# A change to a kernel

A Trainium2 kernel in Tile for eight cores. Each change is traced through the code before it is run; then its result is given, and at the end why.

## The inputs

From the reference program:

~~~python
kernel_name = 'mk_flamingo_gated_d1_seqx_r4_69a3da'
~~~

The reference program's inputs, by name, type and shape, before any split over the cores:

~~~text
x: bfloat16 [8, 256, 1024]
ctx_4096: bfloat16 [8, 256, 1024]
g_xattn: bfloat16 [1]
g_ffn: bfloat16 [1]
L0_xattn_Wt: bfloat16 [256, 256]
L0_xattn_Wp: bfloat16 [256, 256]
L0_xattn_Wg: bfloat16 [256, 256]
L0_xattn_Wz: bfloat16 [256, 32]
L0_xattn_gn_w: bfloat16 [256]
L0_xattn_gn_b: bfloat16 [256]
L0_ffn_A_w: bfloat16 [512, 1024]
L0_ffn_B_w: bfloat16 [1024, 512]
L0_ffn_Wq_w: bfloat16 [16, 1024]
L0_ffn_keys: bfloat16 [64, 16]
~~~

## The kernel

This version passes the check below. Parts that the changes do not touch are left out, as marked.

~~~python
import concourse.bass as bass
from concourse import mybir
from concourse.libnrt import PhysicalAddress, get_dma_mask_from_physical, logical_to_physical_core_id
FP32 = mybir.dt.float32
BF16 = mybir.dt.bfloat16
ACT = mybir.ActivationFunctionType
ALU = mybir.AluOpType
ET = mybir.EngineType
# ... lines 9 to 34 stand in the diff
        "x": (AX, None, None),
        "ctx_4096": (AX, None, None),
        "L0_ffn_A_w": (AX, None),
        "L0_ffn_B_w": (AX, None),
    }
def kernel(tc, ins, outs):
    nc = tc.nc
    out = outs[0]
    x_d = ins["x"][0]
    c_d = ins["ctx_4096"][0]
    v, s, g, te = nc.vector, nc.scalar, nc.gpsimd, nc.tensor
    HS = [slice(0, H), slice(H, D)]
    with tc.sbuf_pool(name="cst", bufs=1) as cp, tc.psum_pool(name="pa", bufs=7) as pa, tc.psum_pool(
        name="pw", bufs=1
    ) as pw:
        def ps(name, dt=FP32):
            return pa.tile([P, 512 if dt == FP32 else 1024], dt, name=name, tag="a")
        def sb(name, shape, dt=FP32):
            return cp.tile(shape, dt, name=name)
        def flat(t):
            return t.rearrange("p a b -> p (a b)")
        x_s = sb("x_s", [P, 2, D], BF16)
        c_s = sb("c_s", [P, 2, D], BF16)
        wt_n = sb("wt_n", [P, 2, C], BF16)
        wz_n = sb("wz_n", [P, 2, 32], BF16)
        wp_n = sb("wp_n", [P, 2, C], BF16)
        wg_n = sb("wg_n", [P, 2, C], BF16)
        a_n = sb("a_n", [80, D], BF16)
        amn = sb("amn", [80, 1])
        amb = sb("amb", [80, P], BF16)
        b_n = sb("b_n", [P, N], BF16)
# ... lines 66 to 73 stand in the diff
        wu = sb("wu", [P, H], BF16)
        ident = sb("ident", [P, P], BF16)
        identf = sb("identf", [P, P])
        grp = sb("grp", [P, P])
        dum = sb("dum", [P, 2])
# ... lines 79 to 94 stand in the diff
            g.memset(identf[:], 0.0)
            g.affine_select(out=identf[:], in_=identf[:], compare_op=ALU.not_equal, fill=1.0, base=0,
                            pattern=[[-1, P]], channel_multiplier=1)
            g.tensor_copy(out=ident[:], in_=identf[:])
            with nc.allow_non_contiguous_dma(reason="tiny"):
                g.dma_start(out=gts[:, 0:1], in_=ins["g_xattn"][:].partition_broadcast(P))
# ... lines 101 to 106 stand in the diff
            v.memset(keys_n[:, 0:64], 0.0)
            v.memset(grp[:], 0.0)
            for i in range(4):
                v.memset(grp[32 * i : 32 * i + 32, 32 * i : 32 * i + 32], 1.0 / 32.0)
            v.memset(cT[:, :, C : C + 1], 0.25)
            tiles = {}
            ops = {}
            def op(f):
                ops[f.__name__] = f
                return f
            def ev(name, dst, src):
                (s.copy if name in ON_ACT else v.tensor_copy)(out=dst, in_=src)
            def rpow(dst, src):
                g.tensor_tensor(out=dst, in0=src, in1=mhalf[:, 0 : dst.shape[1]], op=ALU.pow)
            def new(name, dt=FP32):
                tiles[name] = ps(name, dt)
                return tiles[name]
            def transp(name, n, src, rows=P, width=P):
                pt = new(name, BF16)
                for j in range(n):
                    te.transpose(pt[:, j * width : j * width + width], src(j), ident[0:width, 0:width])
                return pt
            def oct(pt):
                return pt[:].rearrange("p (a b) -> p a b", a=8)
            warm_t = pw.tile([P, H], FP32, name="warm_t", tag="w")
            def fill(n):
                for i in range(n):
                    te.matmul(warm_t[:], lhsT=wu[:, 0:P], rhs=wu[:], start=True, stop=True)
            def small(name, shape, dt=FP32):
                if name not in tiles:
                    tiles[name] = sb(name, shape, dt)
                return tiles[name]
            x1 = sb("x1", [P, 2, D], BF16)
# ... lines 140 to 155 stand in the diff
            def wzt():
                transp("wzt", 2, lambda j: wzb[:, j, :])
            @op
            def wzte():
                s.activation(out=flat(wzT[:]), in_=tiles["wzt"][:, 0:256], func=ACT.Copy, scale=32.0)
            @op
            def wc():
                pt = new("wc")
                for ct in range(2):
                    for ot in range(2):
                        te.matmul(pt[:, ct * C + ot * P : ct * C + ot * P + P],
                                  lhsT=wt_n[:, ot, ct * P : ct * P + P], rhs=wzT[:, ot, :], start=True, stop=True)
            @op
            def wce():
                ev("wce", flat(wcT_[:]), tiles["wc"][:])
            @op
            def wpp():
                transp("wpp", 4, lambda j: wp_n[:, j % 2, (j // 2) * P : (j // 2) * P + P])
            @op
            def wpTe():
                ev("wpTe", flat(wpT_[:]), tiles["wpp"][:, 0:512])
            @op
            def asum():
                if "asum" in ON_ACT:
                    s.activation(out=flat(x1[:])[0:80, 0:D], in_=a_n[:], func=ACT.Copy, scale=1.0 / D, accum_out=amn[:])
                else:
                    v.tensor_scalar(out=flat(x1[:])[0:80, 0:D], in0=a_n[:], scalar1=1.0 / D, scalar2=0.0, op0=ALU.mult,
                                    op1=ALU.add, accum_out=amn[:])
            @op
            def ac():
                v.tensor_scalar(out=amb[:], in0=wu[0:80, 0:P], scalar1=amn[:], scalar2=None, op0=ALU.subtract)
            @op
            def aS():
                pt = new("aS")
                for j in range(8):
                    te.matmul(pt[:, j * 64 : j * 64 + 64], lhsT=a_n[0:64, j * P : j * P + P], rhs=ident[0:64, 0:64],
                              start=True, stop=False)
                    te.matmul(pt[:, j * 64 : j * 64 + 64], lhsT=amb[0:64, :], rhs=ident[0:64, 0:64], start=False,
# ... lines 194 to 200 stand in the diff
                te.transpose(pt[0:80, 0:E], keys_n[:], ident[0:E, 0:E])
            @op
# ... lines 203 to 247 stand in the diff
                cc.wait_inc(cc.sems[-2], 16, acquire=[a_r[:]])
            @op
            def bS():
                transp("bS", 4, lambda j: b_n[:, j * P : j * P + P])
            @op
            def bSe():
                ev("bSe", flat(b_m[:]), tiles["bS"][:, 0:512])
            @op
            def bc3():
                cc.remote_dma_broadcast_einops(b_r[:].rearrange("p r a b -> p r (a b)"), flat(b_m[:]),
                                               remote_sem=cc.sems[-1], repeat="R p f -> S p R f")
                cc.wait_inc(cc.sems[-1], 16, acquire=[b_r[:]])
            def wcT(ct, t):
                return wcT_[:, ct, t * P : t * P + P]
            def wpT(ct, t):
                return wpT_[:, ct, t * P : t * P + P]
            wgT = sb("wgT", [P, 2, C], BF16)
            @op
            def wgp():
                transp("wgp", 4, lambda j: wg_n[:, j % 2, (j // 2) * P : (j // 2) * P + P])
            @op
            def wgTe():
                ev("wgTe", flat(wgT[:]), tiles["wgp"][:, 0:512])
            tg = sb("tg", [P, 2])
# ... lines 272 to 275 left out
            rx = sb("rx", [P, 2])
# ... lines 277 to 281 left out
            def tgop():
                s.activation(out=tg[:], in_=gts[:], func=ACT.Tanh)
            @op
            def S():
                pt = new("S")
                for t in range(2):
                    for dt in range(8):
                        te.matmul(pt[:, t : t + 1], lhsT=cT[:, dt, t * P : t * P + P], rhs=cT[:, dt, C : C + 1],
                                  start=(dt == 0), stop=(dt == 7))
            @op
            def Sse():
                v.tensor_scalar(out=cmn[:], in0=tiles["S"][:, 0:2], scalar1=4.0 / D, scalar2=None, op0=ALU.mult)
                v.tensor_copy(out=Ss[:], in_=tiles["S"][:, 0:2])
            @op
            def SSg():
                g.tensor_copy(out=SS[:, :, 0], in_=Ss[:])
                g.tensor_tensor(out=SS[:, :, 1], in0=Ss[:], in1=SS[:, :, 0], op=ALU.subtract)
            @op
# ... lines 300 to 313 stand in the diff
            @op
            def summ():
                pt = new("G")
                for k in range(2):
                    for t in range(2):
                        for ct in range(2):
                            te.matmul(pt[:, 4 * k + 2 * t : 4 * k + 2 * t + 2],
                                      lhsT=wcT(ct, t) if k else wgT[:, ct, t * P : t * P + P],
                                      rhs=SS[:, ct, :], start=(ct == 0), stop=(ct == 1))
            @op
            def suma():
                v.tensor_copy(out=flat(Gs[:]), in_=tiles["G"][:, 0:8])
            @op
            def sumb():
                v.tensor_tensor(out=G1[:], in0=Gs[:, :, 0], in1=Gs[:, :, 1], op=ALU.add)
            @op
            def sumc():
                v.tensor_scalar(out=ust[:, :, 0], in0=G1[:, 2:4], scalar1=4.0 / D, scalar2=None, op0=ALU.mult)
            at = sb("at", [P, 2])
            na = sb("na", [P, 2])
            junk = sb("junk", [P, C], BF16)
            gwh = sb("gwh", [P, 2])
            rc0 = sb("rc0", [P, 2])
            dmu = sb("dmu", [P, 2])
            sc = sb("sc", [P, 2])
            ck = sb("ck", [P, 2])
            @op
            def gates():
# ... lines 342 to 344 left out
            def gates2():
                v.tensor_scalar(out=rc0[:], in0=gnwb[:, 1, :], scalar1=tg[:, 0:1], scalar2=None, op0=ALU.mult)
                v.tensor_scalar(out=tf[:], in0=tg[:, 1:2], scalar1=2.0, scalar2=None, op0=ALU.mult)
            sq = sb("sq", [P, D], BF16)
            var = sb("var", [P, 2, 2])
            vsum = sb("vsum", [P, 2])
            r2 = sb("r2", [P, 2])
            def per_tile(t):
                tsl = slice(t * P, t * P + P)
                T = str(t)
                x1T = sb("x1T" + T, [P, 8, P], BF16)
                zg = sb("zg" + T, [P, N], BF16)
                zT = sb("zT" + T, [P, 4, P], BF16)
                y = sb("y" + T, [P, D], BF16)
                tiles["y" + T] = y
# ... lines 360 to 366 stand in the diff
                rs = sb("rs" + T, [P, 1])
                m8 = sb("m8" + T, [P, 16])
# ... lines 369 to 374 stand in the diff
                def o(name):
                    def deco(fn):
                        ops[name] = fn
                        return fn
                    return deco
                @o("xTp" + T)
                def _():
                    transp("xTp" + T, 8, lambda j: x_s[:, t, j * P : j * P + P])
                @o("cTp" + T)
                def _():
                    transp("cTp" + T, 8, lambda j: c_s[:, t, j * P : j * P + P])
                def half_ops(h):
                    k = T + str(h)
                    d4 = slice(4 * h, 4 * h + 4)
                    def quad(pt):
                        return pt[:, HS[h]].rearrange("p (a b) -> p a b", a=4)
                    @o("xT" + k + "e")
                    def _():
                        ev("xT" + k + "e", xT[:, d4, tsl], quad(tiles["xTp" + T]))
                    @o("cT" + k + "e")
                    def _():
                        ev("cT" + k + "e", cT[:, d4, tsl], quad(tiles["cTp" + T]))
                    @o("M" + k)
                    def _():
                        pt = new("M" + T) if h == 0 else tiles["M" + T]
                        for dt in range(4 * h, 4 * h + 4):
                            te.matmul(pt[:, 0 : C + 1], lhsT=xT[:, dt, tsl], rhs=cT[:, dt, :], start=(dt == 0),
                                      stop=(dt == 7))
# ... lines 403 to 405 left out
                def _():
                    for h in range(2):
                        v.bn_stats(out=xbn[:, t, 6 * h : 6 * h + 6], in_=x_s[:, t, HS[h]])
                @o("ag" + T)
                def _():
                    v.bn_aggr(out=xmv[:, t, :], in_=xbn[:, t, :])
                    v.tensor_scalar(out=xve[:, t : t + 1], in0=xmv[:, t, 1:2], scalar1=1e-5, scalar2=None,
                                    op0=ALU.add)
                @o("rx" + T)
                def _():
                    rpow(rx[:, t : t + 1], xve[:, t : t + 1])
                def h_ops(h):
                    @o("hc" + T + str(h))
                    def _():
                        hch, ch, xh = hc[:, t, HS[h]], c_s[:, t, HS[h]], x_s[:, t, HS[h]]
                        if "hc" + T + str(h) in ON_POOL:
                            g.tensor_tensor(out=hch, in0=ch, in1=tg[:, 0:1].to_broadcast([P, H]), op=ALU.mult)
                            g.tensor_tensor(out=hch, in0=hch, in1=xh, op=ALU.add)
                        else:
                            v.scalar_tensor_tensor(out=hch, in0=ch, scalar=tg[:, 0:1], in1=xh, op0=ALU.mult,
                                                   op1=ALU.add)
                h_ops(0)
                h_ops(1)
                @o("mh" + T)
                def _():
                    src = tiles["M" + T][:, 0 : C + 1]
                    if "mh" + T in ON_ACT:
                        s.activation(out=mh[:, t, :], in_=src, func=ACT.Identity, scale=rx[:, t : t + 1])
                    else:
                        v.tensor_scalar(out=mh[:, t, :], in0=src, scalar1=rx[:, t : t + 1], scalar2=None,
                                        op0=ALU.mult)
                def u_ops(h):
                    k = T + str(h)
                    @o("u" + k)
                    def _():
                        pt = new("u" + k)
                        for ct in range(2):
                            te.matmul(pt[:], lhsT=wcT(ct, t), rhs=c_s[:, ct, HS[h]], start=(ct == 0), stop=(ct == 1))
                    @o("usq" + k)
# ... lines 445 to 502 stand in the diff
                                           op0=ALU.mult, op1=ALU.mult, accum_out=at[:, t : t + 1])
                @o("na" + T)
                def _():
                    v.scalar_tensor_tensor(out=na[:, t : t + 1], in0=tiles["T1" + T][:, C : C + 1],
                                           scalar=G1[:, t : t + 1], in1=at[:, t : t + 1], op0=ALU.mult,
                                           op1=ALU.subtract)
                @o("gu" + T)
                def _():
                    pt = new("gp" + T)
                    te.matmul(pt[:, 0:3], lhsT=grp[:], rhs=ust[:, t, :], start=True, stop=True)
                @o("gva" + T)
                def _():
                    v.tensor_scalar(out=gjk[:], in0=tiles["gp" + T][:, 1:3], scalar1=1.0, scalar2=0.0, op0=ALU.mult,
                                    op1=ALU.add, accum_out=gus[:, 1:2])
                @o("gvb" + T)
                def _():
                    v.tensor_copy(out=gus[:, 0:1], in_=tiles["gp" + T][:, 0:1])
                @o("gvc" + T)
                def _():
                    v.scalar_tensor_tensor(out=gvr[:], in0=gus[:, 0:1], scalar=gus[:, 0:1], in1=gus[:, 1:2],
                                           op0=ALU.mult, op1=ALU.subtract)
                @o("gvd" + T)
                def _():
# ... lines 526 to 534 stand in the diff
                @o("sab" + T)
                def _():
                    v.tensor_tensor(out=aw[:], in0=ga_(), in1=gwh[:, t : t + 1], op=ALU.mult)
                @o("sac" + T)
                def _():
                    v.tensor_scalar(out=av[:], in0=av[:], scalar1=ga_(), scalar2=1e-5, op0=ALU.mult, op1=ALU.add)
                @o("rs" + T)
                def _():
                    rpow(rs[:], av[:])
                @o("sb" + T)
                def _():
                    v.tensor_tensor(out=sc[:, t : t + 1], in0=aw[:], in1=rs[:], op=ALU.mult)
                @o("rwa" + T)
                def _():
                    v.tensor_scalar(out=dmu[:, t : t + 1], in0=gus[:, 0:1], scalar1=sc[:, t : t + 1], scalar2=-1.0,
                                    op0=ALU.mult, op1=ALU.mult)
# ... lines 551 to 609 stand in the diff
                @o("vs" + T)
                def _():
                    v.scalar_tensor_tensor(out=vst, in0=var[:, t, 0:1], scalar=1e-5, in1=var[:, t, 1:2], op0=ALU.add,
                                           op1=ALU.add)
                @o("r2" + T)
                def _():
# ... lines 616 to 625 stand in the diff
                    v.max(out=m8[:, 8:16], in_=s1[:])
# ... lines 627 to 642 stand in the diff
                @o("f" + T)
                def _():
                    v.tensor_tensor(out=f[:], in0=f[:], in1=rt[:], op=ALU.mult)
                def g_ops(h):
                    k = T + str(h)
                    zsl, esl = slice(h * C, h * C + C), slice(h * 32, h * 32 + 32)
                    @o("zg" + k)
                    def _():
# ... lines 651 to 665 stand in the diff
                            pt = tiles["o" + k] if k == "00" or j else new("o" + k)
                            for nt in range(2 * j, 2 * j + 2):
                                te.matmul(pt[:], lhsT=zT[:, nt, :], rhs=b_r[:, 4 * h : 4 * h + 4, nt, :],
                                          start=(k != "00" and nt == 0), stop=(nt == 3))
                    o_part(0)
                    o_part(1)
                    if k == "00":
                        @o("res" + k)
                        def _():
                            te.matmul(new("o" + k)[:], lhsT=ident[:], rhs=x1[:, t, HS[h]], start=True, stop=False)
                    else:
                        @o("y" + k)
                        def _():
                            v.scalar_tensor_tensor(out=y[:, HS[h]], in0=tiles["o" + k][:], scalar=ck[:, t : t + 1],
                                                   in1=x1[:, t, HS[h]], op0=ALU.add, op1=ALU.add)
                    def y_part(j):
                        name = "y" + k + str(j)
                        cols = slice(h * H + j * C, h * H + j * C + C)
                        src = slice(j * C, j * C + C)
                        @o(name)
                        def _():
                            if name in ON_ACT:
                                s.activation(out=y[:, cols], in_=tiles["o" + k][:, src], func=ACT.Identity,
                                             bias=ck[:, t : t + 1])
                            else:
                                v.tensor_scalar(out=y[:, cols], in0=tiles["o" + k][:, src],
                                                scalar1=ck[:, t : t + 1], scalar2=None, op0=ALU.add)
                    if k == "00":
                        y_part(0)
                        y_part(1)
                g_ops(0)
                g_ops(1)
            per_tile(0)
# ... lines 699 to 706 stand in the diff
                    root = PhysicalAddress.from_phys(
# ... lines 708 to 728 stand in the diff
~~~

## The check

Each version is built for the chip and then run in the instruction-level simulator with its race detector on. The run must end, and the outputs must be finite and agree with the reference within bounds. A version can fail by a data race, a semaphore race, a deadlock, NaN or inf, wrong values, a read of memory that it has not written, or a refusal by the build. The simulator fills memory that was never written with NaN and refuses most reads of bytes that still belong to an earlier tile. Tile gives a tile its slot at its first write; tiles of one tag take their slots in the order in which the code first writes them, while other ready work may be reordered; a deadlock over slots is found when the kernel is built.

## Change 1, to the kernel above

~~~diff
--- before.py
+++ after.py
@@ -9,26 +9,24 @@
 P = 128
 C, D, N, E, R = 256, 1024, 512, 64, 8
 H = 512
-CHUNKS = [(0, 0, 512), (0, 512, 1024), (1, 0, 512), (1, 512, 1024)]
 AX = ("core_a", "core_b", "hbm")
 ORDER = """
-fill.5 bn0 xTp0 xTp1 xT01e bn1 xT00e cTp0 xT10e ag0 cTp1 cT00e wzbg xT11e cT10e fill.1 wpp ag1 rx0 cT01e M10
-cT11e tgop rx1 wpTe kt wzt S kte hc01 wzte wgp asum M00 Sse gates wc wgTe SSg M11 gates2 wce hc10 hc00 M01 mh1
-u01 hh0 mh0 ac summ u00 uh01 usq01 T10 uh00 hmg usq00 suma sumb RR sumc at0 gu0 RRe na0 aS gvb0 gva0 gvc0 ga0
-aSe gvd0 crx coh0 coa0 saa0 cod0 sab0 sac0 coc0 bc2 coe0 cob0 rs0 cof0 u10 cRe xRe hc11 sb0 She u11 usq10 x101
-T11 vsa0 x103 usq11 vsb0 x100 x102 Su gu1 at1 Sue xq00 vsc0 bS gvb1 na1 xq00e r20 gva1 xq03 spx0 ga1 gvc1 bSe
-mx0 gvd1 xq01 mr0 xq02 saa1 z00 xq01e my0 bc3 sac1 xq02e ms0 sab1 rs1 rt0 z01 xq03e mk0 sm0 z02 ex0 sb1 x110
-res00 rc0 bma1 z030 f0 x111 xq10 z031 zg00 xq10e xq11 zg01 xq11e zq00 z10 rwa0 bmb1 zq00e x112 var10 zq01 x113
-o000 zq01e spx1 var11 xq12 mx1 o001 mr1 rwb0 xq12e o010 vs1 y001 y000 r21 xq13 my1 o011 ms1 xq13e g0 mk1 rwa1
-z11 sm1 y01 ex1 z12 rc1 rt1 g1 z130 f1 rwb1 z131 zg10 zg11 fill.1 zq10 zq10e zq11 zq11e o100 o101 o110 y10
-o111 g2 y11 g3
+fill.5 bn0 xTp0 xTp1 xT01e xT00e ag0 cTp0 xT11e xT10e cTp1 cT00e rx0 wzbg tgop cT10e cT11e wzt hc00 wpp bn1
+wzte M00 cT01e wc M10 asum wpTe S ag1 M01 hc01 wce rx1 wgp Sse M11 mh0 wgTe SSg u00 gates2 mh1 hc10 ml0 u01 ac
+usq00 ml1 T1h0 usq01 summ T1l0 suma kt aS sumb kte sumc at0 hmg gu0 gates na0 qk aSe T1h1 gvb0 gva0 qke ga0
+gvc0 u10 bc2 gvd0 saa0 T1l1 sac0 sab0 usq10 bS rs0 at1 u11 bSe na1 sb0 usq11 x100 bc3 hc11 x101 fill.2 gu1
+xq00 res00 gvb1 gva1 xq00e0 bma0 xq01 gvc1 xq00e1 bmb0 ga1 gvd1 var00 xq01e0 xq01e1 saa1 fill.1 sp00 sab1 sac1
+sp01 var01 rwa0 z000 rs1 mx0 mr0 z001 sm0 my0 vs0 sb1 ms0 z010 r20 x110 x111 ex0 xq10 z011 ge0 xq10e1 rt0
+xq10e0 rc0 xq11 bma1 f0 zg00 z100 xq11e1 xq11e0 bmb1 zg01 zq00 var10 sp10 sp11 zq00e zq01 rwa1 mx1 o000 var11
+zq01e sm1 rwb1 mr1 o001 rwb0 vs1 o010 r21 y001 y000 o011 my1 g0 ex1 rt1 ms1 z110 ge1 y01 z101 rc1 z111 f1 zg10
+zg11 fill.1 zq10 zq10e zq11 zq11e o100 o101 o110 y10 o111 y11 g1
 """.split()
 ON_ACT = set("""
-RRe Sue aSe asum bSe cRe cT00e cT01e mh1 wce wpTe xT00e xT01e xT10e xT11e xq00e xq01e xq02e xq03e xq10e xq11e
-xq12e xq13e y000 zq00e zq11e
+aSe asum bSe cT00e cT01e cT11e kte mh0 mh1 wce xT01e xT11e xq00e0 xq00e1 xq10e0 xq10e1 xq11e0 xq11e1 y001
+zq10e zq11e
 """.split())
 ON_POOL = set("""
-hc10 hc11
+hc00 hc10 hc11
 """.split())
 def input_shard_spec():
     return {
@@ -66,8 +64,9 @@
         gnwb = sb("gnwb", [P, 2, 2], BF16)
         gts = sb("gts", [P, 2], BF16)
         keys_n = sb("keys_n", [E, 80], BF16)
-        a_m = sb("a_m", [P, 512], BF16)
-        a_r = sb("a_r", [P, 8, 512], BF16)
+        a_m = sb("a_m", [P, 576], BF16)
+        a_r = sb("a_r", [P, 8, 576], BF16)
+        wq_n = sb("wq_n", [80, P], BF16)
         b_m = sb("b_m", [P, 4, P], BF16)
         b_r = sb("b_r", [P, 8, 4, P], BF16)
         recv = sb("recv", [P, 8, 2, D], BF16)
@@ -79,16 +78,21 @@
         mhalf = sb("mhalf", [P, 2])
         xT = sb("xT", [P, 8, C], BF16)
         cT = sb("cT", [P, 8, C + 1], BF16)
-        with tc.collective(replica_groups=[list(range(8))], shared_outs=[a_r[:], b_r[:], recv[:]], sems=4 * len(CHUNKS) + 2) as cc, tc.manual_schedule():
+        with tc.collective(replica_groups=[list(range(8))], shared_outs=[a_r[:], b_r[:], recv[:]], sems=18) as cc, tc.manual_schedule():
             dma = nc.sync.dma_start
+            def load(dst, nm):
+                dma(out=dst[:], in_=ins["L0_xattn_" + nm][:].rearrange("(t p) c -> p t c", p=P))
             for t in range(2):
                 dma(out=x_s[:, t, :], in_=x_d[t * P : (t + 1) * P, :])
             for t in range(2):
                 dma(out=c_s[:, t, :], in_=c_d[t * P : (t + 1) * P, :])
-            for dst, nm in ((wz_n, "Wz"), (wt_n, "Wt"), (wp_n, "Wp"), (wg_n, "Wg")):
-                dma(out=dst[:], in_=ins["L0_xattn_" + nm][:].rearrange("(t p) c -> p t c", p=P))
+            load(wz_n, "Wz")
+            load(wt_n, "Wt")
+            load(wp_n, "Wp")
+            load(wg_n, "Wg")
             dma(out=a_n[0:64, :], in_=ins["L0_ffn_A_w"][:])
             dma(out=b_n[:], in_=ins["L0_ffn_B_w"][:])
+            pid = g.partition_id()
             v.memset(wu[:], 0.0)
             v.memset(dum[:], 0.0)
             s.activation(out=dum[:], in_=dum[:], func=ACT.Exp)
@@ -101,6 +105,7 @@
                 g.dma_start(out=gts[:, 1:2], in_=ins["g_ffn"][:].partition_broadcast(P))
                 g.dma_start(out=keys_n[:, 64:80], in_=ins["L0_ffn_keys"][:])
                 g.dma_start(out=a_n[64:80, :], in_=ins["L0_ffn_Wq_w"][:])
+                g.dma_start(out=wq_n[64:80, :], in_=ins["L0_ffn_Wq_w"][:, bass.ds(pid * P, P)])
                 g.dma_start(out=gnwb[:, 0, :], in_=ins["L0_xattn_gn_w"][:].rearrange("(t p) -> p t", p=P))
                 g.dma_start(out=gnwb[:, 1, :], in_=ins["L0_xattn_gn_b"][:].rearrange("(t p) -> p t", p=P))
             v.memset(mhalf[:], -0.5)
@@ -140,16 +145,12 @@
             wzb = sb("wzb", [P, 2, P], BF16)
             wzT = sb("wzT", [P, 2, P], BF16)
             wcT_ = sb("wcT_", [P, 2, C], BF16)
-            wpT_ = sb("wpT_", [P, 2, C])
+            wpT_ = sb("wpT_", [P, 2, C], BF16)
             keysT = sb("keysT", [80, E], BF16)
-            wR = sb("wR", [P, 8, E], BF16)
-            cRs = sb("cRs", [P, 2, E], BF16)
-            Sh = sb("Sh", [P, 2, E])
-            Sus = sb("Sus", [P, 2, E])
             @op
             def wzbg():
                 for ot in range(2):
-                    g.tensor_tensor(out=wzb[:, ot, :].rearrange("p (a b) -> p a b", a=4),
+                    v.tensor_tensor(out=wzb[:, ot, :].rearrange("p (a b) -> p a b", a=4),
                                     in0=grp[:].rearrange("p (a b) -> p a b", a=4),
                                     in1=wz_n[:, ot, :].unsqueeze(1).to_broadcast([P, 4, 32]), op=ALU.mult)
             @op
@@ -194,7 +195,7 @@
                               stop=True)
             @op
             def aSe():
-                ev("aSe", a_m[:], tiles["aS"][:, 0:512])
+                ev("aSe", a_m[:, 0:512], tiles["aS"][:, 0:512])
             @op
             def kt():
                 pt = new("kt", BF16)
@@ -203,45 +204,13 @@
             def kte():
                 ev("kte", keysT[64:80, :], tiles["kt"][64:80, 0:E])
             @op
-            def RR():
-                pt = new("RR")
-                for dt in range(8):
-                    te.matmul(pt[:, dt * E : dt * E + E], lhsT=a_n[64:80, dt * P : dt * P + P], rhs=keysT[64:80, :],
-                              start=True, stop=False)
-                    te.matmul(pt[:, dt * E : dt * E + E], lhsT=amb[64:80, :], rhs=keysT[64:80, :], start=False,
-                              stop=True)
-            @op
-            def RRe():
-                ev("RRe", flat(wR[:]), tiles["RR"][:])
-            @op
-            def crx():
-                pt = new("cx")
-                for k, src in enumerate((cT, xT)):
-                    for t in range(2):
-                        o_ = (2 * k + t) * E
-                        for dt in range(8):
-                            te.matmul(pt[:, o_ : o_ + E], lhsT=src[:, dt, t * P : t * P + P], rhs=wR[:, dt, :],
-                                      start=(dt == 0), stop=(dt == 7))
-            @op
-            def cRe():
-                ev("cRe", flat(cRs[:]), tiles["cx"][:, 0 : 2 * E])
-            @op
-            def xRe():
-                v.tensor_copy(out=flat(Sh[:]), in_=tiles["cx"][:, 2 * E : 4 * E])
-            @op
-            def She():
-                v.scalar_tensor_tensor(out=flat(Sh[:]), in0=tiles["cx"][:, 0 : 2 * E], scalar=tg[:, 0:1],
-                                       in1=flat(Sh[:]), op0=ALU.mult, op1=ALU.add)
-            @op
-            def Su():
-                pt = new("Su")
-                for t in range(2):
-                    for ct in range(2):
-                        te.matmul(pt[:, t * E : t * E + E], lhsT=wcT(ct, t), rhs=cRs[:, ct, :], start=(ct == 0),
-                                  stop=(ct == 1))
-            @op
-            def Sue():
-                ev("Sue", flat(Sus[:]), tiles["Su"][:, 0 : 2 * E])
+            def qk():
+                pt = new("qk")
+                te.matmul(pt[:, 0:E], lhsT=wq_n[64:80, :], rhs=keysT[64:80, :], start=True, stop=False)
+                te.matmul(pt[:, 0:E], lhsT=amb[64:80, :], rhs=keysT[64:80, :], start=False, stop=True)
+            @op
+            def qke():
+                ev("qke", a_m[:, 512:576], tiles["qk"][:, 0:E])
             @op
             def bc2():
                 cc.remote_dma_broadcast_einops(a_r[:], a_m[:], remote_sem=cc.sems[-2], repeat="R p f -> S p R f")
@@ -300,14 +269,11 @@
             def hmg():
                 g.tensor_scalar(out=hm[:], in0=cmn[:], scalar1=tg[:, 0:1], scalar2=None, op0=ALU.mult)
                 g.tensor_tensor(out=hm[:], in0=hm[:], in1=xmv[:, :, 0], op=ALU.add)
-            mh = sb("mh", [P, 2, C + 1])
+            mh = sb("mh", [P, 2, C + 1], BF16)
+            ml = sb("ml", [P, 2, C + 1], BF16)
             hc = sb("hc", [P, 2, D], BF16)
             ujk = sb("ujk", [P, H], BF16)
-            ujk2 = sb("ujk2", [P, H], BF16)
             ust = sb("ust", [P, 2, 3])
-            uh = sb("uh", [P, 2])
-            hh = sb("hh", [P, 1])
-            co = sb("co", [P, 4])
             nb = sb("nb", [P, 2])
             Gs = sb("Gs", [P, 4, 2])
             G1 = sb("G1", [P, 4])
@@ -360,7 +326,6 @@
                 gus = sb("gus" + T, [P, 2])
                 gvr = sb("gvr" + T, [P, 1])
                 gjk = sb("gjk" + T, [P, 2])
-                sp = sb("sp" + T, [P, E])
                 rt = sb("rt" + T, [P, 1])
                 av = sb("av" + T, [P, 1])
                 aw = sb("aw" + T, [P, 1])
@@ -369,6 +334,7 @@
                 s1 = sb("s1" + T, [P, E])
                 s2 = sb("s2" + T, [P, E])
                 ex = sb("ex" + T, [P, E])
+                sm = sb("sm" + T, [P, E])
                 ge = sb("ge" + T, [P, E])
                 ss = sb("ss" + T, [P, 1])
                 f = sb("f" + T, [P, 1])
@@ -445,58 +411,56 @@
                     def _():
                         s.activation(out=ujk[:], in_=tiles["u" + k][:], func=ACT.Square, scale=1.0 / 32.0,
                                      accum_out=ust[:, t, 1 + h : 2 + h])
-                    @o("uh" + k)
-                    def _():
-                        v.scalar_tensor_tensor(out=ujk2[:], in0=tiles["u" + k][:], scalar=2.0 / D,
-                                               in1=hc[:, t, HS[h]], op0=ALU.mult, op1=ALU.mult,
-                                               accum_out=uh[:, h : h + 1])
-                def q_ops(q):
-                    k = T + str(q)
-                    h = q // 2
-                    cols = slice(q * C, q * C + C)
-                    d2 = (2 * q, 2 * q + 1)
                     @o("x1" + k)
                     def _():
-                        v.scalar_tensor_tensor(out=x1[:, t, cols],
-                                               in0=tiles["u" + T + str(h)][:, (q % 2) * C : (q % 2) * C + C],
-                                               scalar=sc[:, t : t + 1], in1=hc[:, t, cols], op0=ALU.mult,
-                                               op1=ALU.add)
+                        v.scalar_tensor_tensor(out=x1[:, t, HS[h]], in0=tiles["u" + k][:], scalar=sc[:, t : t + 1],
+                                               in1=hc[:, t, HS[h]], op0=ALU.mult, op1=ALU.add)
                     @o("xq" + k)
                     def _():
-                        pt = new("xq" + T, BF16) if q == 0 else tiles["xq" + T]
-                        for j in d2:
-                            te.transpose(pt[:, j * P : j * P + P], x1[:, t, j * P : j * P + P], ident[:])
+                        transp("xq" + k, 4, lambda j: x1[:, t, (4 * h + j) * P : (4 * h + j) * P + P])
+                    def x1T_evac(i):
+                        q = 2 * h + i
+                        @o("xq" + k + "e" + str(i))
+                        def _():
+                            ev("xq" + k + "e" + str(i), flat(x1T[:, 2 * q : 2 * q + 2, :]),
+                               tiles["xq" + k][:, i * C : i * C + C])
+                    x1T_evac(0)
+                    x1T_evac(1)
                     @o("xq" + k + "e")
                     def _():
-                        ev("xq" + k + "e", flat(x1T[:, 2 * q : 2 * q + 2, :]), tiles["xq" + T][:, cols])
-                    def z_part(name, halves):
-                        @o(name)
+                        ev("xq" + k + "e", flat(x1T[:, 4 * h : 4 * h + 4, :]), tiles["xq" + k][:, 0:H])
+                    @o("sp" + k)
+                    def _():
+                        pt = new("sp" + T) if h == 0 else tiles["sp" + T]
+                        for dt in range(4 * h, 4 * h + 4):
+                            te.matmul(pt[:, 0:E], lhsT=x1T[:, dt, :], rhs=a_r[:, dt, 512:576], start=(dt == 0),
+                                      stop=(dt == 7))
+                    def z_part(c):
+                        @o("z" + k + str(c))
                         def _():
-                            for c in halves:
-                                zk = "z" + T + "ab"[c]
-                                pt = new(zk) if q == 0 else tiles[zk]
-                                for dt in d2:
-                                    te.matmul(pt[:, 0:C], lhsT=x1T[:, dt, :],
-                                              rhs=a_r[:, 4 * c : 4 * c + 4, dt * 64 : dt * 64 + 64],
-                                              start=(dt == 0), stop=(dt == 7))
-                    if q < 3:
-                        z_part("z" + k, (0, 1))
-                    else:
-                        z_part("z" + k + "0", (0,))
-                        z_part("z" + k + "1", (1,))
-                for q in range(4):
-                    q_ops(q)
-                @o("spx" + T)
-                def _():
-                    v.scalar_tensor_tensor(out=sp[:], in0=Sus[:, t, :], scalar=sc[:, t : t + 1], in1=Sh[:, t, :],
-                                           op0=ALU.mult, op1=ALU.add)
+                            zk = "z" + T + "ab"[c]
+                            pt = new(zk) if h == 0 else tiles[zk]
+                            for dt in range(4 * h, 4 * h + 4):
+                                te.matmul(pt[:, 0:C], lhsT=x1T[:, dt, :],
+                                          rhs=a_r[:, 4 * c : 4 * c + 4, dt * 64 : dt * 64 + 64],
+                                          start=(dt == 0), stop=(dt == 7))
+                    z_part(0)
+                    z_part(1)
                 u_ops(0)
                 u_ops(1)
-                @o("T1" + T)
-                def _():
-                    pt = new("T1" + T)
-                    for ct in range(2):
-                        te.matmul(pt[:, 0 : C + 1], lhsT=wpT(ct, t), rhs=mh[:, ct, :], start=(ct == 0), stop=(ct == 1))
+                @o("ml" + T)
+                def _():
+                    v.scalar_tensor_tensor(out=ml[:, t, :], in0=tiles["M" + T][:, 0 : C + 1],
+                                           scalar=rx[:, t : t + 1], in1=mh[:, t, :], op0=ALU.mult, op1=ALU.subtract)
+                def t1_ops(k, w):
+                    @o("T1" + k + T)
+                    def _():
+                        pt = new("T1" + T) if k == "h" else tiles["T1" + T]
+                        for ct in range(2):
+                            te.matmul(pt[:, 0 : C + 1], lhsT=wpT(ct, t), rhs=w[:, ct, :],
+                                      start=(k == "h" and ct == 0), stop=(k == "l" and ct == 1))
+                t1_ops("h", mh)
+                t1_ops("l", ml)
                 @o("at" + T)
                 def _():
                     v.scalar_tensor_tensor(out=junk[:], in0=tiles["T1" + T][:, 0:C], scalar=64.0, in1=wg_n[:, t, :],
@@ -526,9 +490,9 @@
                     v.tensor_scalar(out=gvr[:], in0=gvr[:], scalar1=0.0, scalar2=-0.25, op0=ALU.min, op1=ALU.mult)
                 @o("ga" + T)
                 def _():
-                    te.matmul(tiles["gp" + T][:, 4:5], lhsT=grp[:], rhs=na[:, t : t + 1], start=True, stop=True)
+                    te.matmul(new("ga" + T)[:, 0:1], lhsT=grp[:], rhs=na[:, t : t + 1], start=True, stop=True)
                 def ga_():
-                    return tiles["gp" + T][:, 4:5]
+                    return tiles["ga" + T][:, 0:1]
                 @o("saa" + T)
                 def _():
                     v.tensor_tensor(out=av[:], in0=ga_(), in1=gvr[:], op=ALU.mult)
@@ -551,59 +515,23 @@
                 @o("rwb" + T)
                 def _():
                     v.tensor_tensor(out=ck[:, t : t + 1], in0=dmu[:, t : t + 1], in1=rc0[:, t : t + 1], op=ALU.add)
-                @o("hh" + T)
-                def _():
-                    s.activation(out=sq[:], in_=hc[:, t, :], func=ACT.Square, scale=1.0 / 32.0, accum_out=hh[:])
                 um = ust[:, t, 0:1]
                 hmt = hm[:, t : t + 1]
-                @o("coa" + T)
-                def _():
-                    v.tensor_tensor(out=co[:, 0:1], in0=ust[:, t, 1:2], in1=ust[:, t, 2:3], op=ALU.add)
-                @o("cob" + T)
-                def _():
-                    v.tensor_tensor(out=co[:, 1:2], in0=uh[:, 0:1], in1=uh[:, 1:2], op=ALU.add)
-                @o("coh" + T)
-                def _():
-                    v.tensor_scalar(out=co[:, 2:3], in0=hh[:], scalar1=1e-5, scalar2=None, op0=ALU.add)
-                @o("coc" + T)
-                def _():
-                    v.scalar_tensor_tensor(out=co[:, 2:3], in0=hmt, scalar=hmt, in1=co[:, 2:3], op0=ALU.mult,
-                                           op1=ALU.subtract)
-                @o("cod" + T)
-                def _():
-                    v.tensor_scalar(out=co[:, 3:4], in0=um, scalar1=hmt, scalar2=2.0, op0=ALU.mult, op1=ALU.mult)
-                @o("coe" + T)
-                def _():
-                    v.scalar_tensor_tensor(out=co[:, 0:1], in0=um, scalar=um, in1=co[:, 0:1], op0=ALU.mult,
-                                           op1=ALU.subtract)
-                @o("cof" + T)
-                def _():
-                    v.tensor_tensor(out=co[:, 1:2], in0=co[:, 3:4], in1=co[:, 1:2], op=ALU.subtract)
                 @o("bma" + T)
                 def _():
-                    v.scalar_tensor_tensor(out=nb[:, 0:1], in0=um, scalar=sc[:, t : t + 1], in1=hmt, op0=ALU.mult,
+                    v.scalar_tensor_tensor(out=nb[:, t : t + 1], in0=um, scalar=sc[:, t : t + 1], in1=hmt, op0=ALU.mult,
                                            op1=ALU.add)
                 @o("bmb" + T)
                 def _():
-                    v.tensor_scalar(out=nb[:, 1:2], in0=nb[:, 0:1], scalar1=-1.0 / 32.0, scalar2=None, op0=ALU.mult)
+                    v.tensor_scalar(out=nb[:, t : t + 1], in0=nb[:, t : t + 1], scalar1=-1.0 / 32.0, scalar2=None, op0=ALU.mult)
                 def var_ops(h):
                     @o("var" + T + str(h))
                     def _():
                         s.activation(out=sq[:, HS[h]], in_=x1[:, t, HS[h]], func=ACT.Square, scale=1.0 / 32.0,
-                                     bias=nb[:, 1:2], accum_out=var[:, t, h : h + 1])
+                                     bias=nb[:, t : t + 1], accum_out=var[:, t, h : h + 1])
                 var_ops(0)
                 var_ops(1)
-                st = sc[:, t : t + 1]
                 vst = vsum[:, t : t + 1]
-                @o("vsa" + T)
-                def _():
-                    v.tensor_scalar(out=vst, in0=co[:, 0:1], scalar1=st, scalar2=co[:, 1:2], op0=ALU.mult, op1=ALU.add)
-                @o("vsb" + T)
-                def _():
-                    v.tensor_scalar(out=vst, in0=vst, scalar1=st, scalar2=co[:, 2:3], op0=ALU.mult, op1=ALU.add)
-                @o("vsc" + T)
-                def _():
-                    v.tensor_scalar(out=vst, in0=vst, scalar1=-1.0, scalar2=1e-5, op0=ALU.mult, op1=ALU.max)
                 @o("rt" + T)
                 def _():
                     v.tensor_tensor(out=rt[:], in0=r2[:, t : t + 1], in1=tf[:], op=ALU.mult)
@@ -616,10 +544,10 @@
                     rpow(r2[:, t : t + 1], vsum[:, t : t + 1])
                 @o("mx" + T)
                 def _():
-                    v.max(out=m8[:, 0:8], in_=sp[:])
+                    v.max(out=m8[:, 0:8], in_=tiles["sp" + T][:, 0:E])
                 @o("mr" + T)
                 def _():
-                    v.match_replace(out=s1[:], in_to_replace=m8[:, 0:8], in_values=sp[:],
+                    v.match_replace(out=s1[:], in_to_replace=m8[:, 0:8], in_values=tiles["sp" + T][:, 0:E],
                                     imm_value=-3e38)
                 @o("my" + T)
                 def _():
@@ -627,16 +555,17 @@
                 @o("ms" + T)
                 def _():
                     v.match_replace(out=s2[:], in_to_replace=m8[:, 8:16], in_values=s1[:], imm_value=-3e38)
-                @o("mk" + T)
-                def _():
-                    v.tensor_scalar(out=s2[:], in0=s2[:], scalar1=-2.9e38, scalar2=-1e30, op0=ALU.is_gt, op1=ALU.mult)
                 @o("sm" + T)
                 def _():
-                    v.scalar_tensor_tensor(out=ge[:], in0=sp[:], scalar=m8[:, 0:1], in1=s2[:], op0=ALU.subtract,
-                                           op1=ALU.add)
+                    v.tensor_scalar(out=sm[:], in0=tiles["sp" + T][:, 0:E], scalar1=m8[:, 0:1], scalar2=None,
+                                    op0=ALU.subtract)
                 @o("ex" + T)
                 def _():
-                    s.activation(out=ex[:], in_=ge[:], func=ACT.Exp, scale=r2[:, t : t + 1], accum_out=ss[:])
+                    s.activation(out=ex[:], in_=sm[:], func=ACT.Exp, scale=r2[:, t : t + 1])
+                @o("ge" + T)
+                def _():
+                    v.scalar_tensor_tensor(out=ge[:], in0=s2[:], scalar=-2.9e38, in1=ex[:], op0=ALU.is_le,
+                                           op1=ALU.mult, accum_out=ss[:])
                 @o("rc" + T)
                 def _():
                     v.reciprocal(out=f[:], in_=ss[:])
@@ -651,15 +580,13 @@
                         v.scalar_tensor_tensor(
                             out=zg[:, zsl].rearrange("p (e r) -> p e r", r=R),
                             in0=tiles["z" + T + "ab"[h]][:, 0:C].rearrange("p (e r) -> p e r", r=R), scalar=f[:],
-                            in1=ex[:, esl].unsqueeze(2).to_broadcast([P, 32, R]), op0=ALU.mult, op1=ALU.mult)
+                            in1=ge[:, esl].unsqueeze(2).to_broadcast([P, 32, R]), op0=ALU.mult, op1=ALU.mult)
                     @o("zq" + k)
                     def _():
-                        pt = new("zq" + T, BF16) if h == 0 else tiles["zq" + T]
-                        for j in range(2 * h, 2 * h + 2):
-                            te.transpose(pt[:, j * P : j * P + P], zg[:, j * P : j * P + P], ident[:])
+                        transp("zq" + k, 2, lambda j: zg[:, (2 * h + j) * P : (2 * h + j) * P + P])
                     @o("zq" + k + "e")
                     def _():
-                        ev("zq" + k + "e", flat(zT[:, 2 * h : 2 * h + 2, :]), tiles["zq" + T][:, zsl])
+                        ev("zq" + k + "e", flat(zT[:, 2 * h : 2 * h + 2, :]), tiles["zq" + k][:, 0:C])
                     def o_part(j):
                         @o("o" + k + str(j))
                         def _():
@@ -699,8 +626,8 @@
             per_tile(1)
             GROUPS = [(1,), (2, 4), (3, 5), (6, 7)]
             GROUP_OF = {r: i for i, grp_ in enumerate(GROUPS) for r in grp_}
-            def gather(t, c0, c1, n):
-                rows, cols = slice(t * P, t * P + P), slice(c0, c1)
+            def gather(t, n):
+                rows = slice(t * P, t * P + P)
                 y = tiles["y" + str(t)]
                 for arm in tc.SwitchCoreId([ET.Pool, ET.SP]):
                     rank = arm.logical % 8
@@ -708,21 +635,33 @@
                         logical_to_physical_core_id(arm.logical - rank, arm.node_id_4, trn_type="TRN2"))
                     if rank:
                         mask = get_dma_mask_from_physical(arm.pa.phys, root.phys)
-                        cc.remote_dma(recv[:, rank, t, cols], y[:, cols], remote_sem=cc.sems[4 * n + GROUP_OF[rank]],
-                                      pid=root.pnc, routing_id=root.rid, dma_engine_mask=mask)
+                        for h in range(2):
+                            cc.remote_dma(recv[:, rank, t, HS[h]], y[:, HS[h]],
+                                          remote_sem=cc.sems[8 * t + 4 * h + GROUP_OF[rank]], pid=root.pnc,
+                                          routing_id=root.rid, dma_engine_mask=mask)
                     else:
-                        cc.wait_entry_barrier(synchronizes=[recv[:, :, t, cols]])
-                        dma(out=out[0, rows, cols], in_=y[:, cols])
-                        for i, ranks in enumerate(GROUPS):
+                        def own(h):
+                            dma(out=out[0, rows, HS[h]], in_=y[:, HS[h]])
+                        def others(h, i):
+                            ranks = GROUPS[i]
                             rk = slice(ranks[0], ranks[-1] + 1, max(1, ranks[-1] - ranks[0]))
-                            cc.wait_inc(cc.sems[4 * n + i], sum(16 if r < 4 else 8 for r in ranks),
-                                        acquire=[recv[:, r, t, cols] for r in ranks])
-                            dma(out=out[rk, rows, cols].rearrange("b p d -> p b d"), in_=recv[:, rk, t, cols])
-            for n, (t, c0, c1) in enumerate(CHUNKS):
-                ops["g" + str(n)] = lambda t=t, c0=c0, c1=c1, n=n: gather(t, c0, c1, n)
+                            cc.wait_inc(cc.sems[8 * t + 4 * h + i], sum(16 if r < 4 else 8 for r in ranks),
+                                        acquire=[recv[:, r, t, HS[h]] for r in ranks])
+                            dma(out=out[rk, rows, HS[h]].rearrange("b p d -> p b d"), in_=recv[:, rk, t, HS[h]])
+                        cc.wait_entry_barrier(synchronizes=[recv[:, :, t, :]])
+                        own(0)
+                        others(0, 0)
+                        others(0, 1)
+                        own(1)
+                        others(0, 2)
+                        others(0, 3)
+                        for i in range(4):
+                            others(1, i)
+            ops["g0"] = lambda: gather(0, 0)
+            ops["g1"] = lambda: gather(1, 1)
             for name in ORDER:
                 if name[0:5] == "fill.":
                     fill(int(name[5:]))
                 else:
                     ops.pop(name)()
-            assert all(n[0:2] in ("hc", "hp", "hq", "uh", "hh", "co", "bm", "va", "vs") for n in ops), ops.keys()
+            assert all(n[0:2] in ("hp", "hq", "xq") for n in ops), ops.keys()
~~~

### Trace

1. Hunks in order.
 - ORDER, ON_ACT and ON_POOL are rewritten and CHUNKS is removed. This touches every op's place, the seven-slot tag "a", and which engine evacuates.
 - `a_m`, `a_r` widen from 512 to 576 columns; `wq_n` [80, P] is new.
 - `sems=18` replaces `4 * len(CHUNKS) + 2`; there is a `load` helper and `pid = g.partition_id()`.
 - A Pool DMA fills `wq_n[64:80, :]` from columns `pid * P`.
 - `wpT_` becomes BF16; wR, cRs, Sh, Sus go; `wzbg` moves to Vector.
 - `aSe` writes `a_m[:, 0:512]`; RR, crx, Su and their evacuations go; `qk`, `qke` come.
 - `mh` becomes BF16 with residual `ml`; T1 splits into h and l parts.
 - x1, transpose, z and new sp ops work on halves; `ga` gets its own PSUM tile.
 - The coefficient variance ops go; `nb` is indexed by t; top-k reads PSUM; `ge` carries the mask and sum.
 - zq tiles are split per half; gather covers a whole row tile, as g0 and g1.

2. Semaphores. The old count was 4*4+2 = 18, the same as the constant. New indices are `8 * t + 4 * h + GROUP_OF[rank]`: t=0,h=0 gives 0..3; t=0,h=1 gives 4..7; t=1,h=1 gives 12..15. `sems[-2]` is 16 and `sems[-1]` is 17. There is no overlap, and each group wait uses the index that its senders use. For GROUPS[1]=(2,4), the wait is 16+8=24, as before.

3. Can the seven slots deadlock? The live tags were followed.
 - Start: xTp0, xTp1 are freed by xT00e and xT10e; cTp0, cTp1 by cT01e and cT11e. At wgp the live set is M0, M1, S, wgp: four.
 - Middle: at u11 the live set is u00, u01, T11, u10, bS, u11: six. bSe, na1, x100 and x101 then bring it to two.
 - Around z001: u10, u11, o00, sp0, z0a, z0b: six. sm0, x110 and x111 bring it to three.
 - End: z1a from z100, z1b from z101, then the zq and o tiles, stay below seven.
 No allocation needs an eighth slot, and the frees named come earlier in the list than the next pressure point. Closed.

4. Who writes what `qk` reads? `te.matmul(pt[:, 0:E], lhsT=wq_n[64:80, :], rhs=keysT[64:80, :], start=True, stop=False)` reads rows filled by the new DMA and by `kte`, which precedes qk in ORDER. `amb[64:80, :]` comes from `ac`, after `asum`. Rows 0..63 of `wq_n` are never read. `qke` fills columns 512:576 and `aSe` 0:512; both stand before `bc2`. `a_r[:, dt, 512:576]` is then the chunk of rank dt, matching `pid * P` if pid is 0..7. That builder value is not printed, and the verdict does not rest on it.

5. `z_part` reads `a_r[:, 4 * c : 4 * c + 4, dt * 64 : dt * 64 + 64]`; for dt=7 that ends at 512, clear of the new columns. N is 4*64=256, matching `pt[:, 0:C]`. sp00 follows xq00e0 and xq00e1; sp01 follows xq01e0 and xq01e1; z100 follows xq10e1 and xq10e0. Closed.

6. Operands. `ml` takes M from PSUM and `mh` from SBUF, one PSUM tensor input. `sm` and `match_replace` likewise have one tensor in PSUM; `saa` has `ga_()` in PSUM and `gvr` in SBUF. The Trainium skill's PSUM page allows VectorE at most one tensor input from PSUM, so these hold. Pool's hc00 reads `c_s`, `tg`, `x_s`, all SBUF. `wzbg` on Vector reads SBUF only.

7. Accumulation groups. T10 is opened by T1h0 (`start=(k == "h" and ct == 0)`) and closed by T1l0 at ct=1. sp0 opens at dt=0 and closes at dt=7. z0a opens in z000 and closes in z010. Each is a separate tile, hence a separate bank, so no other start clears its bits. T1l0 follows ml1 and at0 follows T1l0.

8. Producers of scalars. gu0 follows usq00, usq01 and sumc; gu1 follows usq10 and usq11; bma0 follows hmg and sb0; var00 follows bmb0; y001 follows rwb0. With `nb[:, t : t + 1]` the two tiles no longer share cells. vs0 follows var00 and var01. ge0 follows ex0 and ms0; rc0 follows ge0; f0 follows rt0 and rc0. Closed.

9. The final assert leaves xq00e, xq01e, xq10e and xq11e, all starting with "xq". Every other printed op is named in ORDER, so the assert holds.

10. The gather. Formerly g0 covered (0, 0, 512) only and g1 covered (0, 512, 1024). Now `ops["g0"] = lambda: gather(0, 0)`, and its body runs `for h in range(2): cc.remote_dma(recv[:, rank, t, HS[h]], y[:, HS[h]], ...)`, or `own(0)` and `own(1)` on rank 0. One call therefore reads both halves of y0. Who writes them first? Columns 0:256 and 256:512 come from y000 and y001; columns 512:1024 only from op y01, `v.scalar_tensor_tensor(out=y[:, HS[h]], ...)` with h=1.

11. ORDER reads: `o010 r21 y001 y000 o011 my1 g0 ex1 rt1 ms1 z110 ge1 y01`. The loop `ops.pop(name)()` emits in exactly this order. At g0, y001 and y000 have been emitted and y01 has not; it comes six names later. Could another op have written `y0[:, 512:1024]`? `y = sb("y" + T, [P, D], BF16)` is a single tile, and its only printed writers are y_part for "00" (columns 0:512) and the "y"+k op. No memset fills it.

12. Could tracking turn the read into a wait for y01? Dependencies follow emission order: a read emitted before a write makes the later write wait for the read. So y01 waits for the transfer rather than the transfer for y01. The tile's slot exists because y001 wrote part of it, so nothing stops the DMA from being issued. On rank 0, `own(1)` reads `y[:, 512:1024]` for out; on the others the h=1 remote DMA reads the same bytes. All hold the never-written fill.

13. g1 closes last: y10 and y11 both precede it, so t=1 is clean.

14. Weighing. Slots, semaphores, the qk path and the variance rework close. The g0 read of the second half of y0 is certain on every schedule and every core, since the only writer is emitted later. The bytes were never written. The first fault met is the read itself, so the forecast is an uninitialised read.

Verdict before the run: it reads memory that it has not written, or goes out of bounds (chance of passing: 5 in 100).

### Result

The version read memory that it had not written, or went out of bounds.

~~~text
concourse.bass_interp.WorkerFailure: Worker process crashed during simulation: 2 (exit code 1), 3 (exit code 1), 4 (exit code 1), 5 (exit code 1), 6 (exit code 1), 7 (exit code 1), 8 (exit code 1)
Worker 2 raised RuntimeError: Attempt to read data for sbuf tensor y0_211 (id: 73) accessed memory that's uninitialized
(The other workers' errors are in this exception's `raised`, and on stderr.)
~~~

## Trying a fix

Steps 10 to 12 found this: `gather(0, 0)` sends both halves of `y0` at `g0`, before `y01` writes columns 512:1024. The message's `y0_211` is that tile; 211 and id 73 are only its labels. `g0` must stand after `y01`.

~~~diff
--- before.py
+++ after.py
@@ -19,5 +19,5 @@
 sp01 var01 rwa0 z000 rs1 mx0 mr0 z001 sm0 my0 vs0 sb1 ms0 z010 r20 x110 x111 ex0 xq10 z011 ge0 xq10e1 rt0
 xq10e0 rc0 xq11 bma1 f0 zg00 z100 xq11e1 xq11e0 bmb1 zg01 zq00 var10 sp10 sp11 zq00e zq01 rwa1 mx1 o000 var11
-zq01e sm1 rwb1 mr1 o001 rwb0 vs1 o010 r21 y001 y000 o011 my1 g0 ex1 rt1 ms1 z110 ge1 y01 z101 rc1 z111 f1 zg10
+zq01e sm1 rwb1 mr1 o001 rwb0 vs1 o010 r21 y001 y000 o011 my1 ex1 rt1 ms1 z110 ge1 y01 g0 z101 rc1 z111 f1 zg10
 zg11 fill.1 zq10 zq10e zq11 zq11e o100 o101 o110 y10 o111 y11 g1
 """.split()
~~~

With `y000`, `y001` and `y01` all emitted before `g0`, both sends and both local stores wait for real writers of `y0`. The move adds no PSUM tile and changes no semaphore count; `g1` already follows `y10` and `y11`. The remaining risk is a fault that the crash hid, in the tail, the gather's waits or the output values, and it is small. Chance of passing: 90 in 100.

The patched version passed the check.

The pass confirms the order fault: moving `g0` behind `y01` was enough, though the patched version was not run on a chip. The patch cures it: the read of columns 512:1024 now stands after their writer. The sends are still issued half by half, and the h=0 send reads only columns 0:512, so nothing printed shows that it must also wait for `y01`. The six ops that `g0` moved past run on Scalar, Vector and Tensor, not on the Pool or SP engines named in the switch.

## Why change 1 failed

The rule comes from the code's emission order and the runs: a read emitted before the write gets no dependency on it, so each send must stand after the writers of every column it takes.

Before the change, CHUNKS gave g0 columns 0:512 only, and g1, with columns 512:1024, stood after `y01`.

A chip would be harmed too: the transfer has no wait on `y01`, so stale bytes can reach `recv` and `out`. No chip run shows it.

The trace in hindsight. The forecast was right. Steps 10 to 12 decided it.

Step 3's counts stand. At u11 the live set is u00, u01, T11, u10, bS, u11: six, since gp0 was last read by gva0 and ga0 by sab0, both earlier in ORDER. bSe, na1, x100 and x101 then free four, leaving u10 and u11.

Step 4 leaves the partition-id value unprinted, and step 12 rests on how dependencies are tracked. The first result settles the read. It also settles that the slots do not deadlock, because that is found at the build and this version reached the simulator. The patched version's pass shows that no second fault in the `qk` path, the tail or the gather fails this check.

To carry over. When a chunked send is merged into a call over a whole tile, check that every column it reads has its writer earlier in the order list than that call.
